# A change to a kernel

A Trainium2 kernel in Tile for eight cores. Each change is traced through the code before it is run; then its result is given, and at the end why.

## The inputs

From the reference program:

~~~python
kernel_name = 'mk_adaln_d1_jaxref_r8_fa9763'
~~~

The reference program's inputs, by name, type and shape, before any split over the cores:

~~~text
L0_attn_x: bfloat16 [1, 2048, 128]
L0_attn_w_qkv: bfloat16 [128, 16, 192]
L0_attn_b_qkv: bfloat16 [16, 192]
L0_attn_w_out: bfloat16 [16, 64, 128]
L0_attn_b_out: bfloat16 [128]
L0_ffn_Wg: bfloat16 [128, 8]
L0_ffn_bg: bfloat16 [8]
L0_ffn_W1: bfloat16 [8, 128, 512]
L0_ffn_b1: bfloat16 [8, 512]
L0_ffn_W2: bfloat16 [8, 512, 128]
L0_ffn_b2: bfloat16 [8, 128]
L0_c: bfloat16 [1, 128]
L0_wmod: bfloat16 [128, 768]
~~~

## The kernel

This version passes the check below. Lines that stand in the diff are not repeated here, as marked.

~~~python
import math
import ml_dtypes
import numpy as np
import concourse.bass as bass
import concourse.tile as tile
from concourse import mybir
F32 = mybir.dt.float32
BF16 = mybir.dt.bfloat16
ALU = mybir.AluOpType
ACTF = mybir.ActivationFunctionType
AX = mybir.AxisListType
PSUM = bass.MemoryType.PSUM
S, D, H, DH = 2048, 128, 16, 64
E, HF = 8, 512
NCH = 4
SCALE = 1.0 / math.sqrt(192.0)
GROUP = [list(range(8))]
def input_shard_spec():
    return {}
def _bf(a):
    return np.asarray(a, dtype=np.float32).astype(ml_dtypes.bfloat16)
def _rope_tables():
    inv = 1.0 / 10000.0 ** (np.arange(0, DH, 2, dtype=np.float32) / DH)
    fr = np.arange(S, dtype=np.float32)[:, None] * inv[None, :]
    cos, sin = np.cos(fr).T, np.sin(fr).T
    c = np.concatenate([cos] * 4, 0)
    s = np.concatenate([-sin, sin] * 2, 0)
    return np.stack([c, s], 0)
def _slope8(h):
    return 8.0 * 2.0 ** (-0.5 * (h + 1))
def _near_table():
    k = np.arange(128, dtype=np.float64)[:, None]
    q = np.arange(128, dtype=np.float64)[None, :]
    out = np.zeros((8, 128, 4, 128))
    for r in range(8):
        for d in range(3):
            a = k - q - 128 * d
            e = np.where(a <= 0, np.exp(_slope8(r) * np.minimum(a, 0.0)), 0.0)
            out[r, :, d, :] = e
        out[r, :, 3, :] = (k <= q)
    return out
def _far_table():
    p = np.arange(128, dtype=np.float64)[:, None]
    m = np.arange(-14, 2, dtype=np.float64)[None, :]
    return np.stack([np.exp(_slope8(8 + r) * (128 * m + p - 128)) for r in range(8)], 0)
def kernel(tc, ins, outs):
    nc = tc.nc
    out = outs[0]
    x = ins["L0_attn_x"][0, :, :]
    wqkv, bqkv = ins["L0_attn_w_qkv"], ins["L0_attn_b_qkv"]
    wout, bout = ins["L0_attn_w_out"], ins["L0_attn_b_out"]
    Wg, bg = ins["L0_ffn_Wg"], ins["L0_ffn_bg"]
    W1, b1, W2, b2 = ins["L0_ffn_W1"], ins["L0_ffn_b1"], ins["L0_ffn_W2"], ins["L0_ffn_b2"]
    cvec, wmod = ins["L0_c"], ins["L0_wmod"]
    rope_d = nc.inline_tensor(_bf(_rope_tables()), name="rope_tab")
    near_d = nc.inline_tensor(_bf(_near_table()), name="near_tab")
    far_d = nc.inline_tensor(_far_table().astype(np.float32), name="far_tab")
    ident_d = nc.inline_tensor(_bf(np.eye(128)), name="ident_tab")
    ET = mybir.EngineType
    with (
        tc.sbuf_pool(name="cst", bufs=1) as cst,
        tc.sbuf_pool(name="wk", bufs=2) as wk,
        tc.sbuf_pool(name="pp", bufs=1) as pp,
        tc.psum_pool(name="ps_s", bufs=2) as ps_s,
# ... lines 65 to 129 stand in the diff
                inc = cc.remote_dma_broadcast_einops(dst[:], src[:], remote_sem=recv, **pattern)
                cc.wait_inc(recv, inc, acquire=[dst[:]])
# ... lines 132 to 151 stand in the diff
            nc.vector.reciprocal(sc[:], sc[:])
            sil = cst.tile([128, 1], BF16, name="sil")
            nc.vector.tensor_tensor(sil[:], sc[:], cT[:], op=ALU.mult)
            pm = ps_w.tile([128, 8], F32, name="pm", tag="w")
            for j, i in enumerate((0, 1, 3, 4)):
                nc.tensor.matmul(
                    pm[:, j : j + 1], wm[:, 128 * i : 128 * i + 128], sil[:], start=True, stop=True
                )
            modc = cst.tile([128, 4], F32, name="modc")
# ... lines 161 to 186 stand in the diff
            nc.vector.tensor_copy(wrot[:, :, :, 32:64], wq4[:, 0:2, :, 0:32])
            wpk = cst.tile([128, 3, 2, 64], BF16, name="wpk")
            nc.vector.tensor_copy(wpk[:], wq4)
            bpk = cst.tile([1, 5, 2, 64], BF16, name="bpk")
            b4 = brow[:].rearrange("a h (s f) -> a s h f", s=3)
            nc.vector.tensor_copy(bpk[:, 0:3, :, :], b4)
            nc.vector.tensor_copy(bpk[:, 3:5, :, 0:32], b4[:, 0:2, :, 32:64])
            nc.vector.tensor_copy(bpk[:, 3:5, :, 32:64], b4[:, 0:2, :, 0:32])
            pbc = ps_w.tile([128, 8], F32, name="pbc", tag="w")
            for s in range(5):
                nc.tensor.matmul(
                    pbc[:, s : s + 1], bpk[:, s, :, :].rearrange("a h f -> a (h f)"), one1[:],
                    start=True, stop=True,
# ... lines 200 to 248 stand in the diff
                    nc.tensor.matmul(
                        pv[:, t, :, :].rearrange("p h f -> p (h f)"), h[:, 128 * t : 128 * t + 128],
# ... lines 251 to 257 stand in the diff
                    vt = pp.tile([128, nkt, 65], BF16, name=f"vs{c2}", tag=f"vs{hh}", bufs=2)
                    for cc in range((nkt + 3) // 4):
                        n = min(4, nkt - 4 * cc)
                        o = 14 - 2 * c2 + 4 * cc
                        nc.gpsimd.tensor_tensor(
                            vt[:, 4 * cc : 4 * cc + n, :], va[cc][:, 0:n, 1, :],
                            far[:, o : o + n].unsqueeze(2).broadcast_to([128, n, 65]), op=ALU.mult,
                        )
                    vs[c2] = vt
                yield
            class Chunk:
                pass
            chunks = []
            def make_chunk(c):
                ck = Chunk()
                ck.c = c
                Q0 = 4 * c
                units = []
                for kt in range(max(0, Q0 - 2), Q0 + 4):
                    for qt in range(max(kt, Q0), min(kt + 2, Q0 + 3) + 1):
                        units.append((0, kt, qt))
                for kt in range(Q0 + 4):
                    for qt in range(max(kt, Q0), Q0 + 4):
                        units.append((1, kt, qt))
                ck.groups = [units[i : i + 8] for i in range(0, len(units), 8)]
                ck.left = {}
                for u in units:
                    key = (u[0], u[2])
                    ck.left[key] = ck.left.get(key, 0) + 1
                ck.av = None
                ck.first = [True, True]
                return ck
            def runs(group, bank):
                res, i = [], 0
                while i < len(group):
                    h, kt, qt = group[i]
                    n = 1
                    while (
                        i + n < len(group)
                        and group[i + n] == (h, kt, qt + n)
                        and not (bank and (i + n) % 4 == 0)
                    ):
                        n += 1
                    res.append((i, h, kt, qt, n))
                    i += n
                return res
            def scores(ck, group):
                c = ck.c
                sp = ps_s.tile([128, 8, 128], F32, name="sp", tag="sp")
                for o, h, kt, qt, n in runs(group, True):
                    qq = qt - 4 * c
                    nc.tensor.matmul(
                        sp[:, o : o + n, :].rearrange("p a b -> p (a b)"),
                        kz[h][kt // 4][:, 128 * (kt % 4) : 128 * (kt % 4) + 128],
                        qT[c][:, 128 * qq : 128 * (qq + n)],
                        start=True, stop=True,
                    )
                n = len(group)
                pt = pp.tile([128, 8, 128], BF16, name="P", tag="P", bufs=6)
                nc.scalar.activation(pt[:, 0:n, :], sp[:, 0:n, :], ACTF.Exp, scale=SCALE)
                return pt
            def masks(ck, group, pt):
                for o, h, kt, qt, n in runs(group, False):
                    if h == 0:
                        d0 = qt - kt
                        nc.vector.tensor_tensor(
                            pt[:, o : o + n, :], pt[:, o : o + n, :], near[:, d0 : d0 + n, :],
                            op=ALU.mult,
                        )
                    elif kt == qt:
                        nc.vector.tensor_tensor(
                            pt[:, o, :], pt[:, o, :], near[:, 3, :], op=ALU.mult
                        )
            def values(ck, group, pt):
                c = ck.c
                if ck.av is None:
                    ck.av = [
                        ps_av.tile([128, 2, 2, 65], F32, name=f"av{hh}", tag=f"av{hh}")
                        for hh in range(2)
                    ]
                for o, (h, kt, qt) in enumerate(group):
                    hh, j = (qt - 4 * c) // 2, qt % 2
                    ck.left[(h, qt)] -= 1
                    rhs = va[kt // 4][:, kt % 4, 0, :] if h == 0 else vs[qt // 2][:, kt, :]
                    nc.tensor.matmul(
                        ck.av[hh][:, j, h, :], pt[:, o, :], rhs,
# ... lines 344 to 349 stand in the diff
                for hh in range(2):
                    rc = wk.tile([128, 2, 2], F32, name="rc", tag="rc")
                    nc.vector.reciprocal(rc[:], ck.av[hh][:, :, :, 64])
                    on = wk.tile([128, 2, 2, 64], BF16, name="on", tag="on")
                    nc.vector.tensor_tensor(
                        on[:], ck.av[hh][:, :, :, 0:64],
                        rc[:].unsqueeze(3).broadcast_to([128, 2, 2, 64]), op=ALU.mult,
                    )
                    for j in range(2):
                        nc.tensor.transpose(
                            pt2[:, 2 * hh + j, :], on[:, j, :, :].rearrange("p h f -> p (h f)"), ident[:]
                        )
                nc.vector.tensor_scalar(
                    a2a_in[c // 2][:, 4 * (c % 2) : 4 * (c % 2) + 4, :], pt2[:], bcol[:, 2:3], None,
                    op0=ALU.add,
# ... lines 365 to 370 stand in the diff
                nc.gpsimd.tensor_tensor(
                    wos[:], wo[:], gate[:, 0:1, :].broadcast_to([128, 8, 128]), op=ALU.mult
                )
                xb = cst.tile([128, 2, 128], F32, name="xb")
                gb0 = cst.tile([128, 128], F32, name="gb0")
                nc.gpsimd.tensor_tensor(gb0[:], bo_bc[:], gate[:, 0, :], op=ALU.mult)
                nc.gpsimd.tensor_tensor(
                    xb[:], xo[:], gb0[:].unsqueeze(1).broadcast_to([128, 2, 128]), op=ALU.add
                )
                b1f = cst.tile([128, E, 4], F32, name="b1f")
                nc.gpsimd.tensor_copy(b1f[:], b1c[:])
                nb1 = cst.tile([128, E, 4], F32, name="nb1")
                nc.gpsimd.tensor_scalar(nb1[:], b1c[:], -1.0, None, op0=ALU.mult)
                b1z = cst.tile([128, ND, 4, 8], BF16, name="b1z")
                nc.gpsimd.memset(b1z[:], 0.0)
                for e in range(ND):
                    nc.gpsimd.tensor_copy(b1z[:, e, :, e], b1c[:, e, :])
                late.update(wos=wos, xb=xb, b1f=b1f, nb1=nb1, b1z=b1z)
            ND = 5
            def const_rows():
                pc_ = ps_w.tile([8, 128], F32, name="pc_", tag="w")
                for i in range(4 * ND):
                    e, k = divmod(i, 4)
                    nc.tensor.matmul(
                        pc_[:], late["b1z"][:, e, k, :], w2[e // 4][:, e % 4, k, :],
                        start=i == 0, stop=i == 4 * ND - 1,
                    )
                yield
                cr = cst.tile([8, 128], BF16, name="cr")
                nc.vector.tensor_tensor(cr[:], pc_[:], b2t[:], op=ALU.add)
                late["cr"] = cr
                yield
            def ffn(pc):
                po = ps_w.tile([128, 128], F32, name="po", tag="w")
                for r in range(8):
                    nc.tensor.matmul(
                        po[:], a2a_out[pc][:, r, :], late["wos"][:, r, :], start=r == 0, stop=r == 7
                    )
                yield
                x1 = wk.tile([128, 128], F32, name="x1", tag="x1")
                nc.vector.tensor_tensor(x1[:], po[:], late["xb"][:, pc, :], op=ALU.add)
                st2 = wk.tile([128, 6], F32, name="st2", tag="st2")
                mv2 = wk.tile([128, 2], F32, name="mv2", tag="mv2")
                nc.vector.bn_stats(st2[:], x1[:])
                nc.vector.bn_aggr(mv2[:], st2[:])
                yield
                rs2 = wk.tile([128, 1], F32, name="rs2", tag="rs2")
                ln_rstd(rs2[:], mv2[:, 1:2])
                yield
                xh2 = wk.tile([128, 128], BF16, name="xh2", tag="xh2")
                nc.vector.tensor_scalar(
                    xh2[:], x1[:], mv2[:, 0:1], rs2[:, 0:1], op0=ALU.subtract, op1=ALU.mult
                )
                pt = ps_w.tile([128, 128], BF16, name="pt3", tag="w")
                nc.tensor.transpose(pt[:], xh2[:], ident[:])
                yield
                h2 = wk.tile([128, 128], BF16, name="h2", tag="h2")
                nc.vector.tensor_scalar(
# ... lines 429 to 443 stand in the diff
                            late["nb1"][:, e, :].unsqueeze(2).broadcast_to([128, 4, 128]), op=ALU.max,
                        )
                    else:
                        for k in range(4):
# ... lines 448 to 516 stand in the diff
                        try:
                            next(fillers[0])
# ... lines 519 to 548 stand in the diff
~~~

## The check

Each version is built for the chip and then run in the instruction-level simulator with its race detector on. The run must end, and the outputs must be finite and agree with the reference within bounds. A version can fail by a data race, a semaphore race, a deadlock, NaN or inf, wrong values, a read of memory that it has not written, or a refusal by the build. The simulator fills memory that was never written with NaN and refuses most reads of bytes that still belong to an earlier tile. Tile gives a tile its slot at its first write; tiles of one tag take their slots in the order in which the code first writes them, while other ready work may be reordered; a deadlock over slots is found when the kernel is built.

## Change 1, to the kernel above

~~~diff
--- before.py
+++ after.py
@@ -65,65 +65,81 @@
         tc.psum_pool(name="ps_av", bufs=1) as ps_av,
         tc.psum_pool(name="ps_w", bufs=2) as ps_w,
     ):
-        nc.scalar.preload_act_table_set("natural_log_exp_and_others")
-        pid = nc.sync.partition_id()
         cT = cst.tile([128, 1], BF16, name="cT")
         wm = cst.tile([128, 768], BF16, name="wm")
         ident = cst.tile([128, 128], BF16, name="ident")
+        x0 = cst.tile([128, 4, 128], BF16, name="x0")
         xo = cst.tile([128, 2, 128], BF16, name="xo")
         wq = cst.tile([128, 2, 192], BF16, name="wq")
         brow = cst.tile([1, 2, 192], BF16, name="brow")
         rope = [cst.tile([128, 2, 512], BF16, name=f"rope{c}") for c in range(NCH)]
         near = cst.tile([128, 4, 128], BF16, name="near")
         far = cst.tile([128, 16], F32, name="far")
+        wo = cst.tile([128, 8, 128], BF16, name="wo")
+        bo_bc = cst.tile([128, 128], BF16, name="bo_bc")
+        b1c = cst.tile([128, E, 4], BF16, name="b1c")
+        b2t = cst.tile([8, 128], BF16, name="b2t")
+        wg = cst.tile([128, 8], BF16, name="wg")
+        bg_bc = cst.tile([128, 8], BF16, name="bg_bc")
+        w1 = [cst.tile([128, 4, HF], BF16, name=f"w1_{i}") for i in range(2)]
+        w2 = [cst.tile([128, 4, 4, 128], BF16, name=f"w2_{i}") for i in range(2)]
         def load_rope(c):
-            nc.sync.dma_start(
+            return nc.sync.dma_start(
                 out=rope[c][:], in_=rope_d[:, :, 512 * c : 512 * (c + 1)].rearrange("s p t -> p s t")
             )
-        nc.scalar.dma_start(out=cT[:], in_=cvec[0:1, :].rearrange("a d -> d a"))
-        nc.scalar.dma_start(out=wm[:], in_=wmod[:, :])
-        nc.scalar.dma_start(out=ident[:], in_=ident_d[:, :])
-        for pc in range(2):
-            nc.sync.dma_start(out=xo[:, pc, :], in_=x[bass.ds(pid * 128 + 1024 * pc, 128), :])
-        wsplit = wqkv.rearrange("d (a r) f -> r d a f", a=2)
-        nc.sync.dma_start(
-            out=wq[:], in_=wsplit[bass.ds(pid, 1), :, :, :].rearrange("r d a f -> (r d) a f")
-        )
-        bsplit = bqkv.rearrange("(a r) f -> r a f", a=2)
-        nc.sync.dma_start(out=brow[:], in_=bsplit[bass.ds(pid, 1), :, :])
-        load_rope(0)
-        nc.sync.dma_start(
-            out=near[:], in_=near_d[bass.ds(pid, 1), :, :, :].rearrange("a p d q -> p (a d) q")
-        )
-        nc.sync.dma_start(out=far[:], in_=far_d[bass.ds(pid, 1), :, :].rearrange("a p m -> p (a m)"))
-        for c in range(1, NCH):
-            load_rope(c)
-        wo = cst.tile([128, 8, 128], BF16, name="wo")
-        nc.sync.dma_start(out=wo[0:64, :, :], in_=wout[0:8, :, :].rearrange("r d m -> d r m"))
-        nc.sync.dma_start(out=wo[64:128, :, :], in_=wout[8:16, :, :].rearrange("r d m -> d r m"))
-        bo_bc = cst.tile([128, 128], BF16, name="bo_bc")
-        nc.sync.dma_start(out=bo_bc[:], in_=bout[:].partition_broadcast(128))
-        b1c = cst.tile([128, E, 4], BF16, name="b1c")
-        nc.sync.dma_start(out=b1c[:], in_=b1[:, :].rearrange("e (p c) -> p e c", c=4))
-        b2t = cst.tile([8, 128], BF16, name="b2t")
-        nc.sync.dma_start(out=b2t[:], in_=b2[:, :])
-        wg = cst.tile([128, 8], BF16, name="wg")
-        nc.sync.dma_start(out=wg[:], in_=Wg[:, :])
-        bg_bc = cst.tile([128, 8], BF16, name="bg_bc")
-        nc.sync.dma_start(out=bg_bc[:], in_=bg[:].partition_broadcast(128))
-        w1 = [cst.tile([128, 4, HF], BF16, name=f"w1_{i}") for i in range(2)]
-        w2 = [cst.tile([128, 4, 4, 128], BF16, name=f"w2_{i}") for i in range(2)]
-        for i in range(2):
-            nc.sync.dma_start(out=w1[i][:], in_=W1[4 * i : 4 * i + 4, :, :].rearrange("e d h -> d e h"))
+        def loads():
+            nc.scalar.dma_start(out=x0[:], in_=x[0:512, :].rearrange("(p t) d -> p t d", t=4))
+            nc.scalar.dma_start(out=cT[:], in_=cvec[0:1, :].rearrange("a d -> d a"))
+            nc.scalar.dma_start(out=wm[:], in_=wmod[:, :])
+            nc.scalar.preload_act_table_set("natural_log_exp_and_others")
+            nc.sync.dma_start(out=ident[:], in_=ident_d[:, :])
+            pid = nc.sync.partition_id()
+            for pc in range(2):
+                nc.sync.dma_start(out=xo[:, pc, :], in_=x[bass.ds(pid * 128 + 1024 * pc, 128), :])
+            wsplit = wqkv.rearrange("d (a r) f -> r d a f", a=2)
             nc.sync.dma_start(
-                out=w2[i][:], in_=W2[4 * i : 4 * i + 4, :, :].rearrange("e (p c) d -> p e c d", c=4)
+                out=wq[:], in_=wsplit[bass.ds(pid, 1), :, :, :].rearrange("r d a f -> (r d) a f")
             )
+            bsplit = bqkv.rearrange("(a r) f -> r a f", a=2)
+            nc.sync.dma_start(out=brow[:], in_=bsplit[bass.ds(pid, 1), :, :])
+            load_rope(0)
+            nc.sync.dma_start(
+                out=near[:], in_=near_d[bass.ds(pid, 1), :, :, :].rearrange("a p d q -> p (a d) q")
+            )
+            nc.sync.dma_start(
+                out=far[:], in_=far_d[bass.ds(pid, 1), :, :].rearrange("a p m -> p (a m)")
+            )
+            load_rope(1)
+            load_rope(2)
+        def late_loads(after):
+            def behind(d):
+                tc.add_manual_dep(
+                    d.ins, after.ins.name,
+                    mybir.DependencyInfo(mybir.DependencyClass.Sync, mybir.DependencyReason.DATA),
+                    reason="bulk loads follow the gather",
+                )
+            behind(load_rope(3))
+            behind(nc.sync.dma_start(out=wo[0:64, :, :], in_=wout[0:8, :, :].rearrange("r d m -> d r m")))
+            nc.sync.dma_start(out=wo[64:128, :, :], in_=wout[8:16, :, :].rearrange("r d m -> d r m"))
+            nc.sync.dma_start(out=bo_bc[:], in_=bout[:].partition_broadcast(128))
+            nc.sync.dma_start(out=b1c[:], in_=b1[:, :].rearrange("e (p c) -> p e c", c=4))
+            nc.sync.dma_start(out=b2t[:], in_=b2[:, :])
+            nc.sync.dma_start(out=wg[:], in_=Wg[:, :])
+            nc.sync.dma_start(out=bg_bc[:], in_=bg[:].partition_broadcast(128))
+            for i in range(2):
+                behind(nc.sync.dma_start(
+                    out=w1[i][:], in_=W1[4 * i : 4 * i + 4, :, :].rearrange("e d h -> d e h")
+                ))
+                behind(nc.sync.dma_start(
+                    out=w2[i][:], in_=W2[4 * i : 4 * i + 4, :, :].rearrange("e (p c) d -> p e c d", c=4)
+                ))
         a2a_in = [cst.tile([128, 8, 128], BF16, name=f"a2a_in{i}") for i in range(2)]
         a2a_out = [cst.tile([128, 8, 128], BF16, name=f"a2a_out{i}") for i in range(2)]
         fin_in = [cst.tile([128, 128], BF16, name=f"fin_in{i}") for i in range(2)]
         fin_out = [cst.tile([128, 8, 128], BF16, name=f"fin_out{i}") for i in range(2)]
-        h_in = [cst.tile([128, 128], BF16, name=f"h_in{i}") for i in range(2)]
-        hT = [cst.tile([128, 8, 128], BF16, name=f"hT{i}") for i in range(2)]
+        h_in = cst.tile([128, 2, 128], BF16, name="h_in")
+        hT0 = cst.tile([128, 512], BF16, name="hT0")
+        hT = cst.tile([128, 2, 8, 128], BF16, name="hT")
         def spread(dst, src, pattern):
             with tc.collective(replica_groups=GROUP, shared_outs=[dst[:]], sems=1) as cc:
                 (recv,) = cc.sems
@@ -132,20 +148,23 @@
         GATHER = dict(repeat="R p f -> S p R f")
         SWAP = dict(rearrange="R p S f -> S p R f")
         eps = cst.tile([128, 1], F32, name="eps")
-        nc.gpsimd.memset(eps[:], 1e-5)
         one1 = cst.tile([1, 1], BF16, name="one1")
-        nc.gpsimd.memset(one1[:], 1.0)
         kz = [[cst.tile([128, 512], BF16, name=f"kz{h}_{c}") for c in range(NCH)] for h in range(2)]
         qT = [cst.tile([128, 512], BF16, name=f"qT{c}") for c in range(NCH)]
         va = [cst.tile([128, 4, 2, 65], BF16, name=f"va{c}") for c in range(NCH)]
-        for c in range(NCH):
-            nc.gpsimd.memset(kz[0][c][64:128, :], 0.0)
-            nc.gpsimd.memset(kz[1][c][0:64, :], 0.0)
-            nc.gpsimd.memset(va[c][:, :, :, 64:65], 1.0)
+        def clears():
+            nc.gpsimd.memset(eps[:], 1e-5)
+            nc.gpsimd.memset(one1[:], 1.0)
+            for c in range(NCH):
+                nc.gpsimd.memset(kz[0][c][64:128, :], 0.0)
+                nc.gpsimd.memset(kz[1][c][0:64, :], 0.0)
+                nc.gpsimd.memset(va[c][:, :, :, 64:65], 1.0)
         def ln_rstd(rs, var):
             nc.scalar.activation(rs, var, ACTF.Ln, bias=eps[:, 0:1])
             nc.scalar.activation(rs, rs, ACTF.Exp, scale=-0.5)
-        with tc.manual_schedule(engines={ET.PE, ET.Activation, ET.DVE}):
+        with tc.manual_schedule(engines={ET.PE, ET.Activation, ET.DVE, ET.SP, ET.Pool}):
+            loads()
+            clears()
             sc = cst.tile([128, 1], F32, name="sc")
             nc.scalar.activation(sc[:], cT[:], ACTF.Exp, scale=-1.0)
             nc.vector.tensor_scalar(sc[:], sc[:], 1.0, None, op0=ALU.add)
@@ -161,26 +180,45 @@
             nc.vector.tensor_copy(modc[:], pm[:, 0:4])
             m1 = modc[:].rearrange("p (a b) -> p a b", b=2)[:, :, 1]
             nc.vector.tensor_scalar(m1, m1, 1.0, None, op0=ALU.add)
-            st = cst.tile([128, 2, 6], F32, name="st")
-            mv = cst.tile([128, 2, 2], F32, name="mv")
-            rs = cst.tile([128, 2], F32, name="rs")
-            for t in range(2):
-                nc.vector.bn_stats(st[:, t, :], xo[:, t, :])
-                nc.vector.bn_aggr(mv[:, t, :], st[:, t, :])
-            ln_rstd(rs[:], mv[:, :, 1])
-            xh = cst.tile([128, 2, 128], BF16, name="xh")
-            for t in range(2):
+            wide = ps_s.tile([128, 8, 128], F32, name="wide", tag="sp")
+            def spin(n, cols=128):
+                for _ in range(n):
+                    nc.tensor.matmul(
+                        wide[:, 0, :][:, 0:cols], ident[:], ident[:, 0:cols], start=True, stop=True
+                    )
+            def norm(src, n, dst):
+                st = cst.tile([128, n, 6], F32, name=f"st{n}")
+                mv = cst.tile([128, n, 2], F32, name=f"mv{n}")
+                rs = cst.tile([128, n], F32, name=f"rs{n}")
+                xh = cst.tile([128, n, 128], BF16, name=f"xh{n}")
+                for t in range(n):
+                    nc.vector.bn_stats(st[:, t, :], src[:, t, :])
+                for t in range(n):
+                    nc.vector.bn_aggr(mv[:, t, :], st[:, t, :])
+                ln_rstd(rs[:], mv[:, :, 1])
+                yield
+                pt = ps_w.tile([128, n, 128], BF16, name=f"pt{n}", tag="w")
+                for t in range(n):
+                    nc.vector.tensor_scalar(
+                        xh[:, t, :], src[:, t, :], mv[:, t, 0:1], rs[:, t : t + 1],
+                        op0=ALU.subtract, op1=ALU.mult,
+                    )
+                    nc.tensor.transpose(pt[:, t, :], xh[:, t, :], ident[:])
+                yield
                 nc.vector.tensor_scalar(
-                    xh[:, t, :], xo[:, t, :], mv[:, t, 0:1], rs[:, t : t + 1],
-                    op0=ALU.subtract, op1=ALU.mult,
-                )
-                pt = ps_w.tile([128, 128], BF16, name="pt", tag="w")
-                nc.tensor.transpose(pt[:], xh[:, t, :], ident[:])
-                nc.vector.tensor_scalar(
-                    h_in[t][:], pt[:], modc[:, 1:2], modc[:, 0:1], op0=ALU.mult, op1=ALU.add
-                )
-            for t in range(2):
-                spread(hT[t], h_in[t], GATHER)
+                    dst, pt[:], modc[:, 1:2], modc[:, 0:1], op0=ALU.mult, op1=ALU.add
+                )
+                yield
+            spin(28)
+            n4 = norm(x0, 4, hT0[:].rearrange("d (p t) -> d t p", t=4))
+            n2 = norm(xo, 2, h_in[:])
+            next(n4)
+            next(n2)
+            next(n4)
+            next(n2)
+            next(n4)
+            next(n2)
+            spread(hT, h_in, dict(repeat="R p c f -> S p c R f"))
             wrot = cst.tile([128, 2, 2, 64], BF16, name="wrot")
             wq4 = wq[:].rearrange("d h (s f) -> d s h f", s=3)
             nc.vector.tensor_copy(wrot[:, :, :, 0:32], wq4[:, 0:2, :, 32:64])
@@ -200,49 +238,60 @@
                 )
             bcol = cst.tile([128, 5], F32, name="bcol")
             nc.vector.tensor_copy(bcol[:], pbc[:, 0:5])
-            sil_bc = cst.tile([128, 128], BF16, name="sil_bc")
-            nc.vector.tensor_copy(sil_bc[:], sil[:].broadcast_to([128, 128]))
-            pg = ps_w.tile([128, 2, 128], F32, name="pg", tag="w")
-            nc.tensor.matmul(pg[:, 0, :], sil_bc[:], wm[:, 256:384], start=True, stop=True)
-            nc.tensor.matmul(pg[:, 1, :], sil_bc[:], wm[:, 640:768], start=True, stop=True)
             gate = cst.tile([128, 2, 128], F32, name="gate")
-            gsg = cst.tile([128, 2, 128], F32, name="gsg")
-            nc.vector.tensor_scalar(gsg[:], pg[:], 0.0, 2.0, op0=ALU.is_ge, op1=ALU.mult)
-            nc.vector.tensor_scalar(gsg[:], gsg[:], -1.0, None, op0=ALU.add)
-            nc.vector.tensor_tensor(gate[:], pg[:], gsg[:], op=ALU.mult)
-            nc.vector.scalar_tensor_tensor(
-                gate[:], gate[:], 0.25, gsg[:], op0=ALU.max, op1=ALU.mult
-            )
+            def gates():
+                sil_bc = cst.tile([128, 128], BF16, name="sil_bc")
+                nc.vector.tensor_copy(sil_bc[:], sil[:].broadcast_to([128, 128]))
+                pg = ps_w.tile([128, 2, 128], F32, name="pg", tag="w")
+                nc.tensor.matmul(pg[:, 0, :], sil_bc[:], wm[:, 256:384], start=True, stop=True)
+                nc.tensor.matmul(pg[:, 1, :], sil_bc[:], wm[:, 640:768], start=True, stop=True)
+                gsg = cst.tile([128, 2, 128], F32, name="gsg")
+                nc.vector.tensor_scalar(gsg[:], pg[:], 0.0, 2.0, op0=ALU.is_ge, op1=ALU.mult)
+                nc.vector.tensor_scalar(gsg[:], gsg[:], -1.0, None, op0=ALU.add)
+                nc.vector.tensor_tensor(gate[:], pg[:], gsg[:], op=ALU.mult)
+                nc.vector.scalar_tensor_tensor(
+                    gate[:], gate[:], 0.25, gsg[:], op0=ALU.max, op1=ALU.mult
+                )
             vs = {}
             def prep(c):
-                h = hT[c // 2][:, 4 * (c % 2) : 4 * (c % 2) + 4, :].rearrange("p a b -> p (a b)")
+                h = (
+                    hT0[:] if c == 0 else
+                    hT[:, c // 2, 4 * (c % 2) : 4 * (c % 2) + 4, :].rearrange("p a b -> p (a b)")
+                )
+                by_act = c < 2
                 for s in (1, 0):
-                    p0 = ps_w.tile([128, 512], F32, name="p0", tag="w")
-                    nc.tensor.matmul(
-                        p0[:], wpk[:, s, :, :].rearrange("d h f -> d (h f)"), h, start=True, stop=True
-                    )
-                    p1 = ps_w.tile([128, 512], F32, name="p1", tag="w")
-                    nc.tensor.matmul(
-                        p1[:], wrot[:, s, :, :].rearrange("d h f -> d (h f)"), h, start=True, stop=True
-                    )
+                    ps = []
+                    for w in (wpk[:, s, :, :], wrot[:, s, :, :]):
+                        p = ps_w.tile([128, 512], F32, name="p", tag="w")
+                        nc.tensor.matmul(
+                            p[:], w.rearrange("d h f -> d (h f)"), h, start=True, stop=True
+                        )
+                        ps.append(p)
                     yield
-                    t0 = wk.tile([128, 512], BF16, name="t0", tag="t0")
-                    nc.vector.scalar_tensor_tensor(
-                        t0[:], p0[:], bcol[:, s : s + 1], rope[c][:, 0, :], op0=ALU.add, op1=ALU.mult
-                    )
-                    t1 = wk.tile([128, 512], BF16, name="t1", tag="t1")
-                    nc.vector.scalar_tensor_tensor(
-                        t1[:], p1[:], bcol[:, 3 + s : 4 + s], rope[c][:, 1, :],
-                        op0=ALU.add, op1=ALU.mult,
-                    )
-                    eng = nc.vector if c == 0 else nc.gpsimd
+                    ts = []
+                    for i in range(2):
+                        bias = bcol[:, 3 * i + s : 3 * i + s + 1]
+                        t = wk.tile([128, 512], BF16, name=f"t{i}", tag=f"t{i}")
+                        if by_act:
+                            nc.scalar.activation(t[:], ps[i][:], ACTF.Identity, bias=bias)
+                            nc.vector.tensor_tensor(t[:], t[:], rope[c][:, i, :], op=ALU.mult)
+                        else:
+                            nc.vector.scalar_tensor_tensor(
+                                t[:], ps[i][:], bias, rope[c][:, i, :], op0=ALU.add, op1=ALU.mult
+                            )
+                        ts.append(t)
+                    t0, t1 = ts
                     if s == 1:
-                        eng.tensor_tensor(kz[0][c][0:64, :], t0[0:64, :], t1[0:64, :], op=ALU.add)
-                        eng.tensor_tensor(
+                        last = nc.vector.tensor_tensor(
+                            kz[0][c][0:64, :], t0[0:64, :], t1[0:64, :], op=ALU.add
+                        )
+                        nc.vector.tensor_tensor(
                             kz[1][c][64:128, :], t0[64:128, :], t1[64:128, :], op=ALU.add
                         )
+                        if c == 1:
+                            late_loads(last)
                     else:
-                        eng.tensor_tensor(qT[c][:], t0[:], t1[:], op=ALU.add)
+                        nc.vector.tensor_tensor(qT[c][:], t0[:], t1[:], op=ALU.add)
                     yield
                 pv = ps_w.tile([128, 4, 2, 64], F32, name="pv", tag="w")
                 for t in range(4):
@@ -251,7 +300,10 @@
                         wpk[:, 2, :, :].rearrange("d h f -> d (h f)"), start=True, stop=True,
                     )
                 yield
-                nc.vector.tensor_copy(va[c][:, :, :, 0:64], pv[:])
+                if by_act:
+                    nc.scalar.copy(va[c][:, :, :, 0:64], pv[:])
+                else:
+                    nc.vector.tensor_copy(va[c][:, :, :, 0:64], pv[:])
                 for hh in range(2):
                     c2 = 2 * c + hh
                     nkt = 2 * c2 + 2
@@ -344,6 +396,12 @@
                         start=ck.first[hh], stop=ck.left[(h, qt)] == 0, skip_group_check=True,
                     )
                     ck.first[hh] = False
+            def deliver(pc):
+                spread(fin_out[pc], fin_in[pc], GATHER)
+                nc.sync.dma_start(
+                    out=out[0, 1024 * pc : 1024 * (pc + 1), :].rearrange("(r p) d -> p r d", p=128),
+                    in_=fin_out[pc][:],
+                )
             def finish(ck):
                 c = ck.c
                 pt2 = ps_w.tile([128, 4, 128], BF16, name="pt2", tag="w")
@@ -365,6 +423,8 @@
                 )
                 if c % 2 == 1:
                     spread(a2a_out[c // 2], a2a_in[c // 2], SWAP)
+                if c == 3:
+                    deliver(0)
             late = {}
             def late_setup():
                 wos = cst.tile([128, 8, 128], BF16, name="wos")
@@ -429,15 +489,25 @@
                     h2[:], pt[:], modc[:, 3:4], modc[:, 2:3], op0=ALU.mult, op1=ALU.add
                 )
                 yield
-                def up(e):
-                    ph = ps_s.tile([128, 4, 128], F32, name="ph", tag="sp")
+                pgt = ps_w.tile([128, 8], F32, name="pgt", tag="w")
+                nc.tensor.matmul(pgt[:], h2[:], wg[:], start=True, stop=True)
+                hds = {}
+                phs = {}
+                def up(i):
+                    e = order[i]
+                    if i % 2 == 0:
+                        phs[0] = ps_s.tile([128, 8, 128], F32, name="ph", tag="sp")
+                    ph = phs[0][:, 4 * (i % 2) : 4 * (i % 2) + 4, :]
                     for k in range(4):
                         nc.tensor.matmul(
                             ph[:, k, :],
                             w1[e // 4][:, e % 4, :].rearrange("d (p c) -> d c p", c=4)[:, k, :],
                             h2[:], start=True, stop=True,
                         )
-                    hd = wk.tile([128, 4, 128], BF16, name="hd", tag="hd", bufs=4)
+                    return ph
+                def evac(i, ph):
+                    e = order[i]
+                    hd = wk.tile([128, 4, 128], BF16, name="hd", tag="hd", bufs=5)
                     if e < ND:
                         nc.vector.tensor_tensor(
                             hd[:], ph[:],
@@ -448,69 +518,68 @@
                             nc.scalar.activation(
                                 hd[:, k, :], ph[:, k, :], ACTF.Relu, bias=late["b1f"][:, e, k : k + 1]
                             )
-                    return hd
-                order = [0, 5, 1, 6, 2, 7, 3, 4]
-                hds = [up(order[0])]
-                pgt = ps_w.tile([128, 8], F32, name="pgt", tag="w")
-                nc.tensor.matmul(pgt[:], h2[:], wg[:], start=True, stop=True)
-                hds.append(up(order[1]))
-                yield
+                    hds[i] = hd
+                acc = wk.tile([128, 128], F32, name="acc", tag="acc")
+                def down(i):
+                    e = order[i]
+                    pe_ = ps_w.tile([128, 128], F32, name="pe_", tag="w")
+                    for k in range(4):
+                        nc.tensor.matmul(
+                            pe_[:], hds[i][:, k, :], w2[e // 4][:, e % 4, k, :],
+                            start=k == 0, stop=k == 3,
+                        )
+                    return pe_
+                def gather(i, pe_):
+                    e = order[i]
+                    if i == 0:
+                        nc.vector.tensor_scalar(acc[:], pe_[:], gw[:, e : e + 1], None, op0=ALU.mult)
+                    else:
+                        nc.vector.scalar_tensor_tensor(
+                            acc[:], pe_[:], gw[:, e : e + 1], acc[:], op0=ALU.mult, op1=ALU.add
+                        )
+                order = [0, 5, 1, 6, 2, 3, 7, 4]
+                p = [up(0), up(1)]
                 gt = wk.tile([128, 8], F32, name="gt", tag="gt")
                 nc.vector.tensor_tensor(gt[:], pgt[:], bg_bc[:], op=ALU.add)
                 nc.scalar.activation(gt[:], gt[:], ACTF.Exp, scale=-1.0)
-                yield
+                evac(0, p[0])
+                evac(1, p[1])
+                yield
+                p += [up(2), up(3)]
                 nc.vector.tensor_scalar(gt[:], gt[:], 1.0, None, op0=ALU.add)
                 nc.vector.reciprocal(gt[:], gt[:])
                 gw = wk.tile([128, 8], F32, name="gw", tag="gw")
                 nc.vector.scalar_tensor_tensor(gw[:], gt[:], 0.5, gt[:], op0=ALU.is_gt, op1=ALU.mult)
                 gwb = wk.tile([128, 8], BF16, name="gwb", tag="gwb")
                 nc.vector.tensor_copy(gwb[:], gw[:])
-                acc = wk.tile([128, 128], F32, name="acc", tag="acc")
-                pend = None
-                for i in range(8):
-                    e = order[i]
-                    if i == 0:
-                        pgw = ps_w.tile([8, 128], BF16, name="pgw", tag="w")
-                        nc.tensor.transpose(pgw[:], gwb[:], ident[:])
-                        gwT = wk.tile([8, 128], BF16, name="gwT", tag="gwT")
-                        nc.vector.tensor_copy(gwT[:], pgw[:])
-                    pe_ = ps_w.tile([128, 128], F32, name="pe_", tag="w")
-                    for k in range(4):
-                        nc.tensor.matmul(
-                            pe_[:], hds[i][:, k, :], w2[e // 4][:, e % 4, k, :],
-                            start=k == 0, stop=k == 3,
-                        )
-                    if i + 2 < 8:
-                        hds.append(up(order[i + 2]))
-                    if i == 0:
-                        nc.vector.scalar_tensor_tensor(
-                            acc[:], pe_[:], gw[:, e : e + 1], x1[:], op0=ALU.mult, op1=ALU.bypass
-                        ) if False else nc.vector.tensor_scalar(
-                            acc[:], pe_[:], gw[:, e : e + 1], None, op0=ALU.mult
-                        )
-                        pb = ps_w.tile([128, 128], F32, name="pb", tag="w")
-                        nc.tensor.matmul(pb[:], gwT[:], late["cr"][:], start=True, stop=True)
-                        nc.vector.tensor_tensor(acc[:], acc[:], pb[:], op=ALU.add)
-                    else:
-                        nc.vector.scalar_tensor_tensor(
-                            acc[:], pe_[:], gw[:, e : e + 1], acc[:], op0=ALU.mult, op1=ALU.add
-                        )
-                    yield
+                evac(2, p[2])
+                evac(3, p[3])
+                yield
+                d = down(0)
+                pgw = ps_w.tile([8, 128], BF16, name="pgw", tag="w")
+                nc.tensor.transpose(pgw[:], gwb[:], ident[:])
+                gwT = wk.tile([8, 128], BF16, name="gwT", tag="gwT")
+                gather(0, d)
+                nc.vector.tensor_copy(gwT[:], pgw[:])
+                yield
+                for i in range(1, 8):
+                    d = down(i)
+                    if i + 3 < 8:
+                        p.append(up(i + 3))
+                        evac(i + 3, p[i + 3])
+                    gather(i, d)
+                    if i % 2:
+                        yield
+                pb = ps_w.tile([128, 128], F32, name="pb", tag="w")
+                nc.tensor.matmul(pb[:], gwT[:], late["cr"][:], start=True, stop=True)
+                nc.vector.tensor_tensor(acc[:], acc[:], pb[:], op=ALU.add)
                 nc.vector.tensor_tensor(acc[:], acc[:], gate[:, 1, :], op=ALU.mult)
                 nc.vector.tensor_tensor(fin_in[pc][:], acc[:], x1[:], op=ALU.add)
                 yield
-                spread(fin_out[pc], fin_in[pc], GATHER)
-                nc.sync.dma_start(
-                    out=out[0, 1024 * pc : 1024 * (pc + 1), :].rearrange("(r p) d -> p r d", p=128),
-                    in_=fin_out[pc][:],
-                )
-                yield
             for _ in prep(0):
                 pass
-            late_setup()
             fillers = [prep(1)]
-            pend = []
-            done = set()
+            to_mask, pend = [], []
             def advance(n):
                 for _ in range(n):
                     while fillers:
@@ -519,30 +588,41 @@
                             break
                         except StopIteration:
                             fillers.pop(0)
-            def drain(keep):
+            def drain(keep_mask, keep):
+                while len(to_mask) > keep_mask:
+                    item = to_mask.pop(0)
+                    masks(*item[:3])
+                    pend.append(item)
                 while len(pend) > keep:
                     ck, group, pt, last = pend.pop(0)
                     values(ck, group, pt)
                     if last:
                         finish(ck)
+            def setup():
+                gates()
+                yield
+                late_setup()
+                yield
             rate = {0: 3, 1: 2, 2: 2, 3: 2}
             for c in range(NCH):
                 ck = make_chunk(c)
                 for gi, group in enumerate(ck.groups):
                     pt = scores(ck, group)
-                    drain(1)
-                    masks(ck, group, pt)
-                    pend.append((ck, group, pt, gi == len(ck.groups) - 1))
+                    drain(0, 1)
+                    to_mask.append((ck, group, pt, gi == len(ck.groups) - 1))
                     advance(rate[c])
                 if c + 1 < NCH:
                     advance(100)
                     if c + 2 < NCH:
                         fillers.append(prep(c + 2))
+                if c == 0:
+                    fillers.append(setup())
                 if c == 1:
                     fillers.append(const_rows())
                 if c == 2:
                     fillers.append(ffn(0))
-            drain(0)
+            drain(0, 0)
             advance(100)
             for _ in ffn(1):
                 pass
+            deliver(1)
~~~

### Trace

1. The diff in order.
- Loads move into `loads()`; x0 joins; bulk loads move to `late_loads(after)`, tied to a DVE instruction.
- h_in and hT become single tiles; hT0 [128,512] is new.
- Memsets move to `clears()`; SP and Pool join the manual schedule.
- `norm` generators and `spin` replace the norm code; `wide` takes tag "sp".
- Gate work becomes `gates()`; `prep` uses ACT for c<2 and DVE for the adds.
- `deliver` is split from `ffn`, with `deliver(0)` in `finish(3)`.
- `ffn` pairs experts in an 8-wide `ph`; hd gets 5 buffers.
- Masks lag one group through `to_mask`; `setup()` becomes a filler.

2. Do the moved loads still precede their readers? `loads()` and `clears()` are the first calls under the manual schedule, so cT, wm, ident, xo, wq, brow, near, far and rope 0 to 2 are written before `sc`. Rope 3 and wo, b1c, w1, w2 and the rest come from `late_loads(last)` in prep(1). That runs in `advance` during c=0 (3 groups, rate 3, 9 steps against 6 yields). prep(3) and `late_setup` are traced from c=1 on. `pid` is local, and every printed use sits in `loads`. Closed.

3. Can `behind` form a cycle? SP waits for the DVE write of kz[0][1]. That needs hT, which needs h_in, which needs xo, loaded earlier on SP. Nothing before `last` reads a late tile: prep(1) reads rope[1]. Pool's order is clears, the hT spread, then the vs multiplies, and the spread needs only h_in. No loop appears, even if a spread's wait holds its queue until the gather lands.

4. Are the token indices right? x0[p,t] is row 4p+t. `hT0[:].rearrange("d (p t) -> d t p", t=4)` sends transposed column p of slice t to column 4p+t, so hT0 holds tokens 0 to 511 in order. hT[:,pc,r,:] holds token 1024pc+128r+f, and prep(c) takes c//2 with ranks 4(c%2) to +3. For c=3 that is tokens 1536 to 2047. The pattern "R p c f -> S p c R f" fits [128,2,128] into [128,2,8,128]. Closed as far as printed lines show.

5. Do the PSUM banks fit? "sp" is 8·128·4 = 4096 B, two banks, times two slots = 4. av0 and av1 hold 1040 B each, 2 banks. "w" takes 2. Total 8, and `wide` and the new `ph` share "sp". Each `up` writes 4·128·4 = 2048 B at offset 0 or 2048, so one whole bank. Half 1 can be written while half 0 is evacuated, in another bank.

6. Does the norm start deadlock on "w"? First writes run pm, pt4, pt2, pbc. pm is released by the modc copy, which precedes the norms on DVE. pt4 and pt2 take the two slots, and their readers come before pbc. The transposes never accumulate, so their start flags in one bank do no harm; the Trainium skill's PSUM page accepts packed transposes. `wide` is only written, by PE in order, and its next use is the second or third score tile. eps is memset before the first Ln. Closed.

7. Can `finish` ask for a "w" slot while prep holds both? prep leaves two `p` tiles live at yields 1 and 3, and their readers come later on DVE and ACT. A `pt2` requested there would wait on DVE work queued behind its own reader.
- Chunk 0 has 9+10 = 19 units, 3 groups. After its last group pend holds group 1 and to_mask holds group 2.
- In c=1, gi=0 values group 1 and advances prep(2) by 2. gi=1 values group 2 and runs finish(0). prep(2) stands at yield 2, with no "w" tile live.
- finish(1) falls at c=2, gi=1, with prep(3) at yield 2.
- finish(2) falls at c=3, gi=1, with ffn(0) at yield 2, po already read.
The odd rate of 3 applies only in c=0, where no finish occurs. Closed by count.

8. Is fin_in[0] written before `deliver(0)`? finish(3) runs in `drain(0, 0)`, before the last `advance(100)`. Chunk 3 has 12+58 = 70 units, so 9 groups and 18 advances. ffn yields 5 times through h2, 3 more through gather(0), 4 in the loop (i=1,3,5,7), then once after the fin_in write: 13. 18 exceeds 13, so the write is traced first. Its input a2a_out[0] is spread in finish(1), in c=2, before ffn(0) starts.

9. Do ffn's slots rotate? up(0), up(1) fill ph A and are evacuated before the yield; up(2), up(3) fill B. At i=1, up(4) opens C; one `sp` tile may intervene in the other slot; at i=2 up(5) finishes C; i=3 opens D. Never more than two are live. hd: at i=1, hds 1 to 4 are live in 5 slots, and later three to four. Index p[i+3] matches: p has 4 entries when i=1 appends p[4]. On "w": pgt is read before down(0); down(0) and pgw are both read before down(1) and down(2) need slots.

10. Do vs and av slots hold? vs{hh} has two buffers, so prep(2)'s vs replaces chunk 0's. prep(2) reaches that step at c=1, gi=2, after chunk 0's last values at gi=1. prep(3) repeats this one chunk later. av has one buffer, and values of chunk c+1 follow finish(c). P has 6 buffers with about four live.

11. Are the new operands legal and correct? The ACT Identity reads PSUM, has an fp32 [128,1] bias, and writes bf16 SBUF; the skill's ScalarE page gives the cheap functions in every table set. Bias index 3i+s gives s and 3+s, as before. The multiply by rope after a bf16 rounding adds a small error. The kz adds have both inputs starting at the same partition, 0 or 64. Pool touches only SBUF in the printed lines.

12. Are the late dictionary and gate set in time? `setup` is queued after prep(2). Chunk 1 has 5 groups, 10 advances, and advance(100) drains it before `const_rows` is queued. `cr` is made in c=2 and read by ffn(0) in c=3. Closed.

13. The riskiest access is pt2's "w" slot beside prep's two tiles, closed by finish always meeting an even yield; next is fin_in[0], closed by 18 against 13. What remains is the collective's unprinted handling under a manual Pool order. The forecast is a pass.

Verdict before the run: it passes the check (chance of passing: 80 in 100).

### Result

The version passed the check.

## Why change 1 passed

A near version read memory that it had not written, or went out of bounds:

~~~text
concourse.bass_interp.WorkerFailure: Worker process crashed during simulation: 1 (exit code 1), 2 (exit code 1), 3 (exit code 1), 4 (exit code 1), 5 (exit code 1), 7 (exit code 1), 8 (exit code 1)
Worker 1 raised RuntimeError: Attempt to read data for sbuf tensor rope1_120 (id: 14) accessed memory that's uninitialized
(The other workers' errors are in this exception's `raised`, and on stderr.)
~~~

From that version to this one:

~~~diff
--- before.py
+++ after.py
@@ -110,4 +110,6 @@
                 out=far[:], in_=far_d[bass.ds(pid, 1), :, :].rearrange("a p m -> p (a m)")
             )
+            load_rope(1)
+            load_rope(2)
         def late_loads(after):
             def behind(d):
@@ -117,8 +119,5 @@
                     reason="bulk loads follow the gather",
                 )
-            for c in range(1, NCH):
-                d = load_rope(c)
-                if c == 3:
-                    behind(d)
+            behind(load_rope(3))
             behind(nc.sync.dma_start(out=wo[0:64, :, :], in_=wout[0:8, :, :].rearrange("r d m -> d r m")))
             nc.sync.dma_start(out=wo[64:128, :, :], in_=wout[8:16, :, :].rearrange("r d m -> d r m"))
~~~

`prep(1)` multiplies by `rope[c][:, i, :]` for both halves of its s=1 pass. Only after the kz adds does it reach `if c == 1: late_loads(last)`, since `last` is one of those adds. Any table that `prep(1)` reads ahead of that call must therefore be loaded before that call. `load_rope(1)` in `loads()` meets this: `loads()` is the first call under the manual schedule. `load_rope(2)` moves with it, though rope 2 is first read in `prep(2)`, traced after that call.

The near version called `load_rope` for 1, 2 and 3 inside `late_loads`, with only c=3 tied by `behind`. The program's write of rope 1 then came after the multiply that reads it. The message names "sbuf tensor rope1_120" as "uninitialized", which matches. It does not print the reading instruction, but the only reads of rope 1 traced before its load are the s=1 multiplies of `prep(1)`.

Tile derives dependencies from the traced order, so a load written after its reader is made to follow the read and cannot feed it. The `behind` edges only delay loads further. Rope 3, still late, is first read in `prep(3)`, traced after `prep(1)` has run. What the near version's unwritten table would give on a chip was not run.

The trace in hindsight. The forecast was right, and steps 2 and 3 decided it: rope 0 to 2 are loaded first, and "Nothing before `last` reads a late tile". Step 9 has two false statements. "later three to four" live hd tiles: at i=5 three are live, at i=6 two and at i=7 one, still within 5 buffers. "at i=1, up(4) opens C; one `sp` tile may intervene": at two yields per group the ninth and tenth yields of ffn(0) fall in one `advance(2)`. The score tile therefore falls after i=3, between up(6) and up(7), in D; two slots still suffice. Step 10's "about four live" P tiles are three at most: the new one, one in `to_mask` and one in `pend`. The pass settles the open doubt of step 13, the collective under a manual Pool order, for the simulator only. The body of `spread` is printed in full, and its `cc.wait_inc` by default only declares a count: it holds no engine itself, and this core's later accesses of `dst` wait.

To carry over. When loads are moved into a function that is called after a given instruction, check that no tile it loads is read by that instruction or by code traced before it. A manual dependency can delay a load but does not place it ahead of an earlier-written reader.
